# Prologue of the gated cross-attention block: order of the first loads, split load semaphores, and when the FFN weights are prepared

A Trainium2 kernel in raw Bass, reviewed for correctness before it was run.

## The reference

~~~python
import numpy as np
import jax
import jax.numpy as jnp
def _softmax(x, axis=-1):
    return jax.nn.softmax(x, axis=axis)
def _gelu(x):
    return jax.nn.gelu(x, approximate=True)
def _silu(x):
    return jax.nn.silu(x)
def _sigmoid(x):
    return jax.nn.sigmoid(x)
def _layernorm(x, axis=-1, eps=1e-05):
    m = jnp.mean(x, axis=axis, keepdims=True)
    v = jnp.var(x, axis=axis, keepdims=True)
    return (x - m) / jnp.sqrt(v + eps)
def _scatter_add(tgt, idx, src, axis=0):
    return tgt.at[idx].add(src)
def _segment_sum(src, seg, n):
    return jax.ops.segment_sum(src, seg, n)
kernel_name = 'mk_flamingo_gated_d1_seqx_r4_fa5512'
def setup_inputs(seed: int=0):
    np.random.seed(seed)
    _w = jnp.asarray
    def _rec_inputs():
        import jax
        import jax.numpy as jnp
        _rk = jax.random.key(seed)
        x = -0.0003929 + 0.9999 * jax.random.normal(jax.random.fold_in(_rk, 1), (64, 256, 256), jnp.float32)
        _lenS = 256 - jax.random.randint(jax.random.fold_in(_rk, 7), (64,), 0, max(1, 256 // 4) + 1, jnp.int32)
        _lenS2 = 77 - jax.random.randint(jax.random.fold_in(_rk, 8), (64,), 0, max(1, 77 // 4) + 1, jnp.int32)
        _ctx_1024P = jax.random.normal(jax.random.fold_in(_rk, 11), (64, 16, 256), jnp.float32)
        _ctx_1024c = jax.random.dirichlet(jax.random.fold_in(_rk, 511), 0.3 * jnp.ones((16,), jnp.float32), (64, 77))
        _ctx_1024t = jnp.einsum('bsk,bkd->bsd', _ctx_1024c, _ctx_1024P)
        _ctx_1024t = _ctx_1024t * jax.lax.rsqrt(jnp.mean(jnp.square(_ctx_1024t)) + 1e-12) * 0.953939
        ctx_1024 = 2.81802e-05 + 1.00001 * (_ctx_1024t + 0.3 * jax.random.normal(jax.random.fold_in(_rk, 611), (64, 77, 256), jnp.float32))
        _validS = jnp.arange(256)[None, :] < _lenS[:, None]
        _validS2 = jnp.arange(77)[None, :] < _lenS2[:, None]
        _causal = jnp.tril(jnp.ones((256, 256), dtype=bool))
        mask_BxSxS2_ik0 = jnp.where(jnp.broadcast_to(_validS2[:, None, :], (64, 256, 77)), 0, 1).astype(jnp.int32)
        _g = jax.random.normal(jax.random.fold_in(_rk, 9001), (2, 1), jnp.float32)
        _g = jnp.sign(_g) * jnp.maximum(jnp.abs(_g), 1.0) + (_g == 0) * 1.0
        g_xattn = _g[0]
        g_ffn = _g[1]
        return (x, ctx_1024, mask_BxSxS2_ik0, g_xattn, g_ffn)
    x, ctx_1024, mask_BxSxS2_ik0, g_xattn, g_ffn = _rec_inputs()
    def _L0_xattn_setup():
        import jax, jax.numpy as jnp
        import numpy as np
        NEG = -1000000000.0
        key = jax.random.key(seed)
        k1, k2, k3, k4 = jax.random.split(key, 4)
        B, Sq, Sk, D = (8, 512, 512, 256)
        query = jax.random.normal(k1, (B, Sq, D), dtype=jnp.float32)
        memories = jax.random.normal(k2, (B, Sk, D), dtype=jnp.float32)
        mask = jax.random.randint(k3, (B, Sq, Sk), 0, 2).astype(jnp.int32)
        W = jax.random.normal(k4, (D, D), dtype=jnp.float32) * (1.0 / np.sqrt(D))
        b = jnp.zeros((D,), dtype=jnp.float32)
        return {'query': query, 'memories': memories, 'mask': mask, 'W': W, 'b': b}
    _L0_xattn_all = _L0_xattn_setup()
    _L0_xattn_in = {k: v for k, v in _L0_xattn_all.items() if k in ('W', 'b')}
    del _L0_xattn_all
    def _L0_ffn_setup():
        import jax, jax.numpy as jnp
        import numpy as np
        key = jax.random.key(seed)
        kx, kw = jax.random.split(key)
        x = jax.random.normal(kx, (32, 1024, 256), dtype=jnp.float32)
        weight = jax.random.normal(kw, (256, 256), dtype=jnp.float32) * 0.01
        return {'x': x, 'weight': weight}
    _L0_ffn_all = _L0_ffn_setup()
    _L0_ffn_in = {k: v for k, v in _L0_ffn_all.items() if k in ('weight',)}
    del _L0_ffn_all
    return {'x': x, 'ctx_1024': ctx_1024, 'mask_BxSxS2_ik0': mask_BxSxS2_ik0, 'g_xattn': g_xattn, 'g_ffn': g_ffn, 'L0_xattn_W': _L0_xattn_in['W'], 'L0_xattn_b': _L0_xattn_in['b'], 'L0_ffn_weight': _L0_ffn_in['weight']}
def reference(x, ctx_1024, mask_BxSxS2_ik0, g_xattn, g_ffn, L0_xattn_W, L0_xattn_b, L0_ffn_weight):
    import jax
    import jax.numpy as jnp
    def _L0_xattn_ref(query, memories, mask, W, b):
        import jax, jax.numpy as jnp
        import numpy as np
        NEG = -1000000000.0
        q = jnp.einsum('bsd,od->bso', query, W) + b
        add_mask = (1.0 - mask.astype(q.dtype)) * NEG
        attn_logits = jnp.einsum('bqd,bkd->bqk', q, memories) + add_mask
        attn_weights = jax.nn.softmax(attn_logits, axis=-1)
        attn_outputs = jnp.einsum('bqk,bkd->bqd', attn_weights, memories)
        return attn_outputs
    def _L0_ffn_ref(x, weight):
        import jax, jax.numpy as jnp
        import numpy as np
        b_weight = jnp.sign(weight)
        return jnp.einsum('bsi,oi->bso', x, b_weight)
    x = x + jnp.tanh(g_xattn[0]) * _L0_xattn_ref(_layernorm(x, axis=-1), ctx_1024, mask_BxSxS2_ik0, L0_xattn_W, L0_xattn_b)
    x = x + jnp.tanh(g_ffn[0]) * _L0_ffn_ref(_layernorm(x, axis=-1), L0_ffn_weight)
    return x
_drawn_inputs = setup_inputs
def setup_inputs(seed=0):
    import zlib
    import numpy as np
    out = dict(_drawn_inputs(seed))
    spreads = {'L0_xattn_b': (0.0, 0.1)}
    factors = {}
    for name, (base, spread) in spreads.items():
        noise = np.random.default_rng([zlib.crc32(name.encode()), seed]).standard_normal(out[name].shape)
        drawn = base * np.exp(spread * noise) if base else spread * noise
        out[name] = jnp.asarray(drawn.astype(out[name].dtype))
    for name, factor in factors.items():
        out[name] = (out[name] * factor).astype(out[name].dtype)
    return out
~~~

## The kernel before

This version passed the check below.

~~~python
from contextlib import ExitStack
import concourse.bass as bass
from concourse import mybir
F32 = mybir.dt.float32
F32R = mybir.dt.float32r
I32 = mybir.dt.int32
ALU = mybir.AluOpType
ACT = mybir.ActivationFunctionType
AX = mybir.AxisListType
P = 128
R = 4
EPS = 1e-5
NEG = -1e9
DMA = 16
def flamingo_block(nc: bass.Bass, x: bass.AP, ctx: bass.AP, mask: bass.AP, g_xattn: bass.AP,
                   g_ffn: bass.AP, w_q: bass.AP, b_q: bass.AP, w_ffn: bass.AP, out: bass.AP):
    NB, S, D = x.shape
    K = ctx.shape[1]
    T = S // P
    C = D // P
    assert T == 2 and C == 2 and K <= P and NB % R == 0 and R * K <= 512 and T * D <= 512
    x_rows = x.rearrange("b (p j) d -> b p j d", j=T)
    out_rows = out.rearrange("b (p j) d -> b p j d", j=T)
    mask_rows = mask.rearrange("b (p j) k -> b p j k", j=T)
    ctx_keys = ctx.rearrange("b k d -> k b d")
    with ExitStack() as stack:
        def sb(name, shape, dt=F32):
            return stack.enter_context(nc.sbuf_tensor(name, shape, dt))
        def ps(name, shape):
            return stack.enter_context(nc.psum_tensor(name, shape, F32))
        def sem(name):
            return stack.enter_context(nc.semaphore(name))
        ident = sb("ident", [P, P])
        wq_raw = sb("wq_raw", [P, C, D])
        wq_c = sb("wq_c", [P, C, D])
        wf_raw = sb("wf_raw", [P, C, D])
        wf_pos = sb("wf_pos", [P, C, D])
        wf_sign = sb("wf_sign", [P, C, D])
        wf_c = sb("wf_c", [P, C, D])
        wf_t = sb("wf_t", [P, C, D], F32R)
        row_sum = sb("row_sum", [P, 2 * C])
        row_mean = sb("row_mean", [P, 2 * C])
        bq_col = sb("bq_col", [P, C])
        g_raw = sb("g_raw", [P, 2])
        g_tanh = sb("g_tanh", [P, 2])
        gate_attn = sb("gate_attn", [P, T])
        gate_ffn = sb("gate_ffn", [P, T])
        minus_half = sb("minus_half", [P, T])
        eps = sb("eps", [P, T])
        one = sb("one", [P, T])
        x_in = sb("x_in", [P, R, T, D])
        mask_in = sb("mask_in", [P, R, T, K], I32)
        ctx_v = sb("ctx_v", [K, R, D])
        ctx_q = sb("ctx_q", [K, R, D])
        ctx_t = sb("ctx_t", [P, C, 2, K])
        m_sb = sb("m_sb", [P, C, R, K])
        xs = sb("xs", [P, 2, T, D])
        x_t = sb("x_t", [P, 2, C, S])
        neg_mask = sb("neg_mask", [P, 2, T, K])
        neg_l = sb("neg_l", [P, 2, T, K])
        neg_max = sb("neg_max", [P, R, T])
        prob = sb("prob", [P, 2, T, K])
        prob_sum = sb("prob_sum", [P, R, T])
        recip = sb("recip", [P, R, T])
        c1 = sb("c1", [P, R, T])
        p_t = sb("p_t", [K, 2, S])
        x1 = sb("x1", [P, R, T, D])
        x1_hi = sb("x1_hi", [P, 2, C, S], F32R)
        x1_lo = sb("x1_lo", [P, 2, C, S], F32R)
        st1 = sb("st1", [P, 2, T, 6])
        mv1 = sb("mv1", [P, R, T, 2])
        ve1 = sb("ve1", [P, R, T])
        rstd1 = sb("rstd1", [P, R, T])
        mr1 = sb("mr1", [P, R, T])
        shift1 = sb("shift1", [P, R, T])
        st2 = sb("st2", [P, 2, T, 6])
        mv2 = sb("mv2", [P, R, T, 2])
        ve2 = sb("ve2", [P, R, T])
        rstd2 = sb("rstd2", [P, R, T])
        c2 = sb("c2", [P, R, T])
        ffn_scaled = sb("ffn_scaled", [P, 2, D])
        y = sb("y", [P, R, T, D])
        xt_ps = ps("xt_ps", [P, C, S])
        ctx_ps = ps("ctx_ps", [P, 512])
        l_ps = ps("l_ps", [P, 512])
        pt_ps = ps("pt_ps", [P, 512])
        pv_ps = ps("pv_ps", [P, T, D])
        x1t_ps = ps("x1t_ps", [P, C, S])
        ffn_ps = [ps(f"ffn_ps{j}", [P, 512]) for j in range(T)]
        const_loaded = sem("const_loaded")
        ident_ready = sem("ident_ready")
        half_ready = sem("half_ready")
        gate_ready = sem("gate_ready")
        tanh_ready = sem("tanh_ready")
        prep_step = sem("prep_step")
        wq_ready = sem("wq_ready")
        wf_ready = sem("wf_ready")
        wft_psum = sem("wft_psum")
        wft_ready = sem("wft_ready")
        x_loaded = [sem(f"x_loaded{r}") for r in range(R)]
        mask_loaded = [sem(f"mask_loaded{r}") for r in range(R)]
        ctxv_loaded = [sem(f"ctxv_loaded{r}") for r in range(R)]
        ctxq_loaded = [sem(f"ctxq_loaded{h}") for h in range(R // 2)]
        y_stored = [sem(f"y_stored{r}") for r in range(R)]
        stats1_part = sem("stats1_part")
        stats1_done = sem("stats1_done")
        ve1_done = sem("ve1_done")
        rstd1_done = sem("rstd1_done")
        mr1_done = sem("mr1_done")
        shift1_done = sem("shift1_done")
        xs_done = sem("xs_done")
        negmask_done = sem("negmask_done")
        xt_psum = sem("xt_psum")
        xt_done = sem("xt_done")
        l_psum = sem("l_psum")
        logits_done = sem("logits_done")
        exp_done = sem("exp_done")
        pt_psum = sem("pt_psum")
        pt_done = sem("pt_done")
        recip_done = sem("recip_done")
        c1_done = sem("c1_done")
        pv_psum = sem("pv_psum")
        x1_done = sem("x1_done")
        stats2_part = sem("stats2_part")
        stats2_done = sem("stats2_done")
        ve2_done = sem("ve2_done")
        rstd2_done = sem("rstd2_done")
        c2_done = sem("c2_done")
        x1t_psum = sem("x1t_psum")
        hi_done = sem("hi_done")
        lo_done = sem("lo_done")
        ffn_psum = sem("ffn_psum")
        ffn_scaled_done = sem("ffn_scaled_done")
        y_done = sem("y_done")
        y_last_done = sem("y_last_done")
        ctx_psum = sem("ctx_psum")
        ctx_done = sem("ctx_done")
        def at_least(eng, s, value):
            if not isinstance(value, int) or value > 0:
                eng.wait_ge(s, value)
        def landed(t0, n):
            return t0 * (DMA // R) + DMA * (n // R + 1)
        def exists(t0, n):
            return not isinstance(t0, int) or 0 <= t0 + n < NB
        FIRST = R
        LAST = NB - R
        END = NB + 3
        def pipeline(eng, slot):
            for t in range(FIRST):
                slot(t - t % R, t % R)
            with eng.Fori(FIRST // R, LAST // R) as group:
                for r in range(R):
                    slot(group * R, r)
            for t in range(LAST, END):
                slot(t - t % R, t % R)
        block = stack.enter_context(nc.Block())
        @block.sync
        def _(sp):
            def load(t0, n):
                i = n % R
                sp.dma_start(x_in[:, i], x_rows[t0 + n]).then_inc(x_loaded[i], DMA)
                sp.dma_start(mask_in[:, i], mask_rows[t0 + n]).then_inc(mask_loaded[i], DMA)
                sp.dma_start(ctx_v[:, i], ctx_keys[:, t0 + n]).then_inc(ctxv_loaded[i], DMA)
            sp.dma_start(ctx_q[:, 0:2], ctx_keys[:, 0:2]).then_inc(ctxq_loaded[0], DMA)
            sp.dma_start(wq_raw[:], w_q.rearrange("(c p) i -> p c i", c=C)).then_inc(const_loaded, DMA)
            sp.dma_start(x_in[:, 0], x_rows[0]).then_inc(x_loaded[0], DMA)
            sp.dma_start(bq_col[:], b_q.rearrange("(c p) -> p c", c=C),
                         allow_slow_non_contiguous=True).then_inc(const_loaded, DMA)
            sp.dma_start(g_raw[:, 0:1], g_xattn.partition_broadcast(P)).then_inc(const_loaded, DMA)
            sp.dma_start(g_raw[:, 1:2], g_ffn.partition_broadcast(P)).then_inc(const_loaded, DMA)
            sp.dma_start(wf_raw[:], w_ffn.rearrange("(c p) i -> p c i", c=C)).then_inc(const_loaded, DMA)
            sp.dma_start(mask_in[:, 0], mask_rows[0]).then_inc(mask_loaded[0], DMA)
            sp.dma_start(ctx_v[:, 0], ctx_keys[:, 0]).then_inc(ctxv_loaded[0], DMA)
            load(0, 1)
            sp.dma_start(ctx_q[:, 2:4], ctx_keys[:, 2:4]).then_inc(ctxq_loaded[1], DMA)
            load(0, 2)
            def slot(t0, r):
                t = t0 + r
                if r % 2 == 0 and exists(t0, r + 4):
                    sp.wait_ge(ctx_psum, 2 * t + 1)
                    sp.dma_start(ctx_q[:, r:r + 2],
                                 ctx_keys[:, bass.ds(t + 4, 2)]).then_inc(ctxq_loaded[r // 2], DMA)
                if exists(t0, r - 3):
                    i = (r - 3) % R
                    at_least(sp, y_done, t - 2)
                    at_least(sp, y_last_done, t - 2)
                    sp.dma_start(out_rows[t - 3], y[:, i]).then_inc(y_stored[i], DMA)
                if exists(t0, r + 3):
                    at_least(sp, x1_done, t)
                    at_least(sp, pv_psum, t)
                    at_least(sp, negmask_done, t)
                    load(t0, r + 3)
            pipeline(sp, slot)
            for i in range(R):
                sp.wait_ge(y_stored[i], DMA * (NB // R))
        @block.gpsimd
        def _(pool):
            pool.memset(ident[:], 0.0).then_inc(ident_ready, 1)
            pool.memset(minus_half[:], -0.5).then_inc(half_ready, 1)
            pool.memset(eps[:], EPS).then_inc(half_ready, 1)
            pool.memset(one[:], 1.0).then_inc(half_ready, 1)
            pool.wait_ge(ident_ready, 1)
            pool.affine_select(out=ident[:], in_=ident[:], compare_op=ALU.not_equal, fill=1.0, base=0,
                               pattern=[[-1, P]], channel_multiplier=1).then_inc(ident_ready, 1)
            pool.wait_ge(half_ready, 3)
            def add_eps(mv, ve, i, k, stats, ve_done):
                pool.wait_ge(stats, k)
                pool.tensor_tensor(ve[:, i], mv[:, i, :, 1], eps[:], ALU.add).then_inc(ve_done, 1)
            def power(ve, res, i, k, ve_done, res_done):
                pool.wait_ge(ve_done, k)
                pool.tensor_tensor(res[:, i], ve[:, i], minus_half[:], ALU.pow).then_inc(res_done, 1)
            def negmask(n):
                pool.tensor_scalar(neg_mask[:, n % 2], mask_in[:, n % R], -1.0, NEG, ALU.add,
                                   ALU.mult).then_inc(negmask_done, 1)
            def shift(i, k):
                pool.wait_ge(rstd1_done, k)
                pool.tensor_tensor(mr1[:, i], mv1[:, i, :, 0], rstd1[:, i], ALU.mult).then_inc(mr1_done, 1)
                pool.wait_ge(mr1_done, k)
                pool.tensor_tensor(shift1[:, i], one[:], mr1[:, i], ALU.subtract).then_inc(shift1_done, 1)
            for n in range(2):
                add_eps(mv1, ve1, n, n + 1, stats1_done, ve1_done)
                power(ve1, rstd1, n, n + 1, ve1_done, rstd1_done)
                shift(n, n + 1)
            pool.wait_ge(mask_loaded[0], DMA)
            negmask(0)
            pool.wait_ge(gate_ready, 2)
            def slot(t0, r):
                t = t0 + r
                if exists(t0, r + 1) and exists(t0, r - 1):
                    add_eps(mv1, ve1, (r + 1) % R, t + 2, stats1_done, ve1_done)
                    power(ve1, rstd1, (r + 1) % R, t + 2, ve1_done, rstd1_done)
                    shift((r + 1) % R, t + 2)
                if exists(t0, r - 3):
                    i = (r - 3) % R
                    pool.wait_ge(ffn_scaled_done, t - 2)
                    if exists(t0, r - 7):
                        pool.wait_ge(y_stored[i], landed(t0, r - 7))
                    pool.tensor_tensor(y[:, i, T - 1], ffn_scaled[:, (r - 3) % 2], x1[:, i, T - 1],
                                       ALU.add).then_inc(y_last_done, 1)
                if exists(t0, r + 1):
                    pool.wait_ge(mask_loaded[(r + 1) % R], landed(t0, r + 1))
                    at_least(pool, logits_done, t)
                if exists(t0, r - 2):
                    add_eps(mv2, ve2, (r - 2) % R, t - 1, stats2_done, ve2_done)
                if exists(t0, r + 1):
                    negmask(r + 1)
                if exists(t0, r - 2):
                    i = (r - 2) % R
                    power(ve2, rstd2, i, t - 1, ve2_done, rstd2_done)
                    pool.wait_ge(rstd2_done, t - 1)
                    pool.tensor_tensor(c2[:, i], rstd2[:, i], gate_ffn[:], ALU.mult).then_inc(c2_done, 1)
            pipeline(pool, slot)
        @block.scalar
        def _(act):
            def scale_rows(t0, n):
                i = n % R
                act.wait_ge(shift1_done, t0 + n + 1)
                act.wait_ge(x_loaded[i], landed(t0, n))
                at_least(act, xt_psum, t0 + n - 1)
                for j in range(T):
                    ins = act.activation(xs[:, n % 2, j], x_in[:, i, j], ACT.Identity,
                                         scale=rstd1[:, i, j:j + 1], bias=shift1[:, i, j:j + 1])
                ins.then_inc(xs_done, 1)
            def keys_step(count):
                act.wait_ge(ctx_psum, count)
                act.activation(ctx_t[:], ctx_ps[:, 0:C * 2 * K].rearrange("p (c b k) -> p c b k", c=C, b=2),
                               ACT.Copy).then_inc(ctx_done, 1)
            def m_step(c, pair, count):
                act.wait_ge(ctx_psum, count)
                act.activation(m_sb[:, c, 2 * pair:2 * pair + 2],
                               ctx_ps[:, 0:2 * K].rearrange("p (b k) -> p b k", b=2),
                               ACT.Copy, scale=-1.0).then_inc(ctx_done, c + 1)
            act.wait_ge(const_loaded, 5 * DMA)
            act.activation(g_tanh[:], g_raw[:], ACT.Tanh).then_inc(tanh_ready, 1)
            keys_step(1)
            m_step(0, 0, 2)
            m_step(1, 0, 4)
            scale_rows(0, 0)
            act.wait_ge(wft_psum, 1)
            for i in range(C):
                ins = act.activation(wf_t[:, i], ffn_ps[i][:, 0:D], ACT.Copy)
            ins.then_inc(wft_ready, 1)
            def slot(t0, r):
                t = t0 + r
                if exists(t0, r):
                    act.wait_ge(xt_psum, t + 1)
                    at_least(act, l_psum, t - 1)
                    act.activation(x_t[:, r % 2], xt_ps[:], ACT.Copy).then_inc(xt_done, 1)
                if r % 2 == 0 and exists(t0, r + 2):
                    keys_step(2 * t + 5)
                if r % 2 == 1 and exists(t0, r + 1):
                    m_step(1, (r // 2 + 1) % 2, 2 * t + 6)
                if exists(t0, r - 1):
                    act.wait_ge(pt_psum, t)
                    at_least(act, pv_psum, t - 2)
                    act.activation(p_t[:, (r - 1) % 2], pt_ps[0:K, 0:S], ACT.Copy).then_inc(pt_done, 1)
                if exists(t0, r - 2):
                    act.wait_ge(x1t_psum, t - 1)
                    at_least(act, ffn_psum, t - 3)
                    act.activation(x1_hi[:, r % 2], x1t_ps[:], ACT.Copy).then_inc(hi_done, 1)
                if exists(t0, r - 3):
                    act.wait_ge(c2_done, t - 2)
                    act.wait_ge(ffn_psum, t - 2)
                    at_least(act, y_last_done, t - 4)
                    act.activation(ffn_scaled[:, (r - 3) % 2], ffn_ps[T - 1][:, 0:D], ACT.Copy,
                                   scale=c2[:, (r - 3) % R, T - 1:T]).then_inc(ffn_scaled_done, 1)
                if exists(t0, r + 1):
                    scale_rows(t0, r + 1)
                if r % 2 == 0 and exists(t0, r + 2):
                    m_step(0, (r // 2 + 1) % 2, 2 * t + 6)
                if exists(t0, r):
                    act.wait_ge(logits_done, t + 1)
                    at_least(act, pt_psum, t - 1)
                    for j in range(T):
                        ins = act.activation(prob[:, r % 2, j], neg_l[:, r % 2, j], ACT.Exp, scale=-1.0,
                                             bias=neg_max[:, r, j:j + 1],
                                             accum_out=prob_sum[:, r, j:j + 1])
                    ins.then_inc(exp_done, 1)
            pipeline(act, slot)
        @block.vector
        def _(dve):
            def moments(src, st, i, n, part):
                for j in range(T):
                    ins = dve.bn_stats(st[:, n % 2, j], src[:, i, j])
                ins.then_inc(part, 1)
            def combine(st, mv, i, n, done):
                for j in range(T):
                    ins = dve.bn_aggr(mv[:, i, j], st[:, n % 2, j])
                ins.then_inc(done, 1)
            def stats1(n):
                dve.wait_ge(x_loaded[n], DMA)
                moments(x_in, st1, n, n, stats1_part)
                dve.wait_ge(stats1_part, n + 1)
                combine(st1, mv1, n, n, stats1_done)
            step = [0]
            def prepared(ins):
                step[0] += 1
                ins.then_inc(prep_step, 1)
                return step[0]
            dve.wait_ge(const_loaded, 5 * DMA)
            dve.wait_ge(prep_step, prepared(dve.tensor_reduce(row_sum[:, 0:C], wq_raw[:], AX.X, ALU.add)))
            dve.wait_ge(prep_step, prepared(dve.tensor_tensor(row_sum[:, 0:C], row_sum[:, 0:C], bq_col[:],
                                                              ALU.subtract)))
            dve.wait_ge(prep_step, prepared(dve.tensor_scalar(row_mean[:, 0:C], row_sum[:, 0:C], 1.0 / D,
                                                              None, ALU.mult)))
            for c in range(C):
                ins = dve.tensor_scalar(wq_c[:, c], wq_raw[:, c], row_mean[:, c:c + 1], None, ALU.subtract)
            ins.then_inc(wq_ready, 1)
            stats1(0)
            stats1(1)
            dve.wait_ge(prep_step, prepared(dve.tensor_scalar(wf_pos[:], wf_raw[:], 0.0, None, ALU.is_gt)))
            dve.wait_ge(prep_step, prepared(dve.tensor_scalar(wf_sign[:], wf_raw[:], 0.0, None, ALU.is_lt)))
            dve.wait_ge(prep_step, prepared(dve.tensor_tensor(wf_sign[:], wf_pos[:], wf_sign[:],
                                                              ALU.subtract)))
            dve.wait_ge(prep_step, prepared(dve.tensor_reduce(row_sum[:, C:2 * C], wf_sign[:], AX.X, ALU.add)))
            dve.wait_ge(prep_step, prepared(dve.tensor_scalar(row_mean[:, C:2 * C], row_sum[:, C:2 * C],
                                                              1.0 / D, None, ALU.mult)))
            for c in range(C):
                ins = dve.tensor_scalar(wf_c[:, c], wf_sign[:, c], row_mean[:, C + c:C + c + 1], None,
                                        ALU.subtract)
            ins.then_inc(wf_ready, 1)
            dve.wait_ge(tanh_ready, 1)
            for j in range(T):
                dve.tensor_copy(gate_attn[:, j:j + 1], g_tanh[:, 0:1])
                ins = dve.tensor_copy(gate_ffn[:, j:j + 1], g_tanh[:, 1:2])
                ins.then_inc(gate_ready, 1)
            def slot(t0, r):
                t = t0 + r
                if exists(t0, r + 1) and exists(t0, r - 1):
                    dve.wait_ge(stats1_part, t + 2)
                if exists(t0, r - 1):
                    dve.wait_ge(exp_done, t)
                    dve.reciprocal(recip[:, (r - 1) % R], prob_sum[:, (r - 1) % R]).then_inc(recip_done, 1)
                if exists(t0, r + 1) and exists(t0, r - 1):
                    combine(st1, mv1, (r + 1) % R, r + 1, stats1_done)
                if exists(t0, r - 3):
                    i = (r - 3) % R
                    dve.wait_ge(ffn_psum, t - 2)
                    dve.wait_ge(c2_done, t - 2)
                    if exists(t0, r - 7):
                        dve.wait_ge(y_stored[i], landed(t0, r - 7))
                    for j in range(T - 1):
                        ins = dve.scalar_tensor_tensor(out=y[:, i, j], in0=ffn_ps[j][:, 0:D],
                                                       scalar=c2[:, i, j:j + 1], in1=x1[:, i, j],
                                                       op0=ALU.mult, op1=ALU.add)
                    ins.then_inc(y_done, 1)
                if exists(t0, r - 2):
                    dve.wait_ge(x1_done, t - 1)
                    moments(x1, st2, (r - 2) % R, r, stats2_part)
                if exists(t0, r - 2):
                    dve.wait_ge(stats2_part, t - 1)
                    dve.wait_ge(hi_done, t - 1)
                    dve.tensor_tensor(x1_lo[:, r % 2], x1t_ps[:], x1_hi[:, r % 2].bitcast(F32),
                                      ALU.subtract).then_inc(lo_done, 1)
                    combine(st2, mv2, (r - 2) % R, r, stats2_done)
                if exists(t0, r):
                    dve.wait_ge(l_psum, t + 1)
                    dve.wait_ge(negmask_done, t + 1)
                    at_least(dve, exp_done, t - 1)
                if exists(t0, r - 1):
                    i = (r - 1) % R
                    dve.wait_ge(recip_done, t)
                    dve.tensor_tensor(c1[:, i], recip[:, i], gate_attn[:], ALU.mult).then_inc(c1_done, 1)
                if exists(t0, r):
                    for j in range(T):
                        ins = dve.tensor_tensor_reduce(out=neg_l[:, r % 2, j],
                                                       in0=l_ps[:, j * K:(j + 1) * K],
                                                       in1=neg_mask[:, r % 2, j], scale=1.0, scalar=3.0e38,
                                                       op0=ALU.add, op1=ALU.min,
                                                       accum_out=neg_max[:, r, j:j + 1])
                    ins.then_inc(logits_done, 1)
                if exists(t0, r - 1):
                    i = (r - 1) % R
                    dve.wait_ge(pv_psum, t)
                    dve.wait_ge(c1_done, t)
                    at_least(dve, y_last_done, t - 4)
                    for j in range(T):
                        ins = dve.scalar_tensor_tensor(out=x1[:, i, j], in0=pv_ps[:, j],
                                                       scalar=c1[:, i, j:j + 1], in1=x_in[:, i, j],
                                                       op0=ALU.mult, op1=ALU.add)
                    ins.then_inc(x1_done, 1)
                if exists(t0, r + 2):
                    dve.wait_ge(x_loaded[(r + 2) % R], landed(t0, r + 2))
                    moments(x_in, st1, (r + 2) % R, r, stats1_part)
            pipeline(dve, slot)
        @block.tensor
        def _(pe):
            def keys_step(pair, count):
                at_least(pe, ctx_done, count - 1)
                for c in range(C):
                    for b in range(2):
                        at = (c * 2 + b) * K
                        ins = pe.transpose(ctx_ps[:, at:at + K],
                                           ctx_q[:, 2 * pair + b, c * P:(c + 1) * P], ident[0:K, 0:K])
                ins.then_inc(ctx_psum, 1)
            def m_step(c, count):
                pe.wait_ge(ctx_done, count)
                for o in range(C):
                    ins = pe.matmul(ctx_ps[:, 0:2 * K], wq_c[:, o, c * P:(c + 1) * P],
                                    ctx_t[:, o].rearrange("p b k -> p (b k)"),
                                    start=(o == 0), stop=(o == C - 1))
                ins.then_inc(ctx_psum, c + 1)
            pe.wait_ge(ident_ready, 2)
            pe.wait_ge(ctxq_loaded[0], DMA)
            keys_step(0, 1)
            pe.wait_ge(const_loaded, 5 * DMA)
            pe.wait_ge(wq_ready, 1)
            m_step(0, 1)
            m_step(1, 2)
            pe.wait_ge(wf_ready, 1)
            for i in range(C):
                for o in range(C):
                    ins = pe.transpose(ffn_ps[i][:, o * P:(o + 1) * P], wf_c[:, o, i * P:(i + 1) * P],
                                       ident[:])
            ins.then_inc(wft_psum, 1)
            pe.wait_ge(wft_ready, 1)
            def slot(t0, r):
                t = t0 + r
                if exists(t0, r):
                    pe.wait_ge(xs_done, t + 1)
                    at_least(pe, xt_done, t)
                    for c in range(C):
                        for j in range(T):
                            ins = pe.transpose(xt_ps[:, c, j * P:(j + 1) * P],
                                               xs[:, r % 2, j, c * P:(c + 1) * P], ident[:])
                    ins.then_inc(xt_psum, 1)
                if r % 2 == 0 and exists(t0, r + 2):
                    pe.wait_ge(ctxq_loaded[(r // 2 + 1) % 2], landed(t0, r + 2))
                    keys_step((r // 2 + 1) % 2, 2 * t + 5)
                if r % 2 == 1 and exists(t0, r + 1):
                    m_step(1, 2 * t + 4)
                if exists(t0, r - 1):
                    pe.wait_ge(exp_done, t)
                    at_least(pe, pt_done, t - 1)
                    for j in range(T):
                        ins = pe.transpose(pt_ps[0:K, j * P:(j + 1) * P], prob[:, (r - 1) % 2, j], ident[:])
                    ins.then_inc(pt_psum, 1)
                if exists(t0, r - 2):
                    pe.wait_ge(x1_done, t - 1)
                    at_least(pe, lo_done, t - 2)
                    for c in range(C):
                        for j in range(T):
                            ins = pe.transpose(x1t_ps[:, c, j * P:(j + 1) * P],
                                               x1[:, (r - 2) % R, j, c * P:(c + 1) * P], ident[:])
                    ins.then_inc(x1t_psum, 1)
                if exists(t0, r):
                    pe.wait_ge(xt_done, t + 1)
                    if r % 2 == 0:
                        pe.wait_ge(ctx_done, 2 * t + 4)
                    at_least(pe, logits_done, t)
                    for j in range(T):
                        for c in range(C):
                            ins = pe.matmul(l_ps[:, j * K:(j + 1) * K],
                                            x_t[:, r % 2, c, j * P:(j + 1) * P], m_sb[:, c, r],
                                            start=(c == 0), stop=(c == C - 1))
                    ins.then_inc(l_psum, 1)
                if exists(t0, r - 1):
                    i = (r - 1) % R
                    pe.wait_ge(pt_done, t)
                    pe.wait_ge(ctxv_loaded[i], landed(t0, r - 1))
                    at_least(pe, x1_done, t - 1)
                    for j in range(T):
                        ins = pe.matmul(pv_ps[:, j], p_t[:, (r - 1) % 2, j * P:(j + 1) * P], ctx_v[:, i],
                                        start=True, stop=True)
                    ins.then_inc(pv_psum, 1)
                if r % 2 == 0 and exists(t0, r + 2):
                    m_step(0, 2 * t + 5)
                if exists(t0, r - 2):
                    pe.wait_ge(lo_done, t - 1)
                    at_least(pe, y_done, t - 2)
                    at_least(pe, ffn_scaled_done, t - 2)
                    for j in range(T):
                        for n, part in enumerate((x1_hi, x1_lo)):
                            for c in range(C):
                                ins = pe.matmul(ffn_ps[j][:, 0:D], part[:, r % 2, c, j * P:(j + 1) * P],
                                                wf_t[:, c], start=(n == 0 and c == 0),
                                                stop=(n == 1 and c == C - 1))
                    ins.then_inc(ffn_psum, 1)
            pipeline(pe, slot)
_INS = ["x", "ctx_1024", "mask_BxSxS2_ik0", "g_xattn", "g_ffn", "L0_xattn_W", "L0_xattn_b", "L0_ffn_weight"]
def kernel(**inputs):
    import numpy as _np
    import concourse.bacc as _bacc
    from concourse import mybir as _mybir
    from concourse.bass_utils import run_bass_kernel_spmd as _run
    nc = _bacc.Bacc("TRN2", target_bir_lowering=False, num_devices=1)
    arrays, args = {}, []
    for name in _INS:
        a = _np.ascontiguousarray(inputs[name])
        arrays[f"in_{name}_dram"] = a
        args.append(nc.dram_tensor(f"in_{name}_dram", a.shape, _mybir.dt.from_np(a.dtype), kind="ExternalInput").ap())
    out = nc.dram_tensor("out_0_dram", inputs["x"].shape, _mybir.dt.float32, kind="ExternalOutput").ap()
    flamingo_block(nc, *args, out)
    r = _run(nc, [arrays], core_ids=[0])
    return r.results[0]["out_0_dram"]
~~~

## The change

The change shortens the time before the first batch element enters the pipeline. The single semaphore for constants becomes three, for the query weight and bias, the gates and the FFN weight, so each consumer waits only for what it needs; the loads are reordered to bring x, ctx and W in first. First-batch statistics and row scaling move ahead of the weight work. The transposition of the FFN weights moves behind slot 0 through an `after_first` hook, and TensorE waits for the result only before the first FFN matmul, in slot 2.

~~~diff
--- before.py
+++ after.py
@@ -86,9 +86,11 @@
         pt_ps = ps("pt_ps", [P, 512])
         pv_ps = ps("pv_ps", [P, T, D])
         x1t_ps = ps("x1t_ps", [P, C, S])
         ffn_ps = [ps(f"ffn_ps{j}", [P, 512]) for j in range(T)]
-        const_loaded = sem("const_loaded")
+        wq_loaded = sem("wq_loaded")
+        gates_loaded = sem("gates_loaded")
+        wf_loaded = sem("wf_loaded")
         ident_ready = sem("ident_ready")
         half_ready = sem("half_ready")
         gate_ready = sem("gate_ready")
         tanh_ready = sem("tanh_ready")
@@ -144,11 +146,13 @@
             return not isinstance(t0, int) or 0 <= t0 + n < NB
         FIRST = R
         LAST = NB - R
         END = NB + 3
-        def pipeline(eng, slot):
+        def pipeline(eng, slot, after_first=None):
             for t in range(FIRST):
                 slot(t - t % R, t % R)
+                if t == 0 and after_first:
+                    after_first()
             with eng.Fori(FIRST // R, LAST // R) as group:
                 for r in range(R):
                     slot(group * R, r)
             for t in range(LAST, END):
@@ -160,20 +164,22 @@
                 i = n % R
                 sp.dma_start(x_in[:, i], x_rows[t0 + n]).then_inc(x_loaded[i], DMA)
                 sp.dma_start(mask_in[:, i], mask_rows[t0 + n]).then_inc(mask_loaded[i], DMA)
                 sp.dma_start(ctx_v[:, i], ctx_keys[:, t0 + n]).then_inc(ctxv_loaded[i], DMA)
+            sp.dma_start(x_in[:, 0], x_rows[0]).then_inc(x_loaded[0], DMA)
             sp.dma_start(ctx_q[:, 0:2], ctx_keys[:, 0:2]).then_inc(ctxq_loaded[0], DMA)
-            sp.dma_start(wq_raw[:], w_q.rearrange("(c p) i -> p c i", c=C)).then_inc(const_loaded, DMA)
-            sp.dma_start(x_in[:, 0], x_rows[0]).then_inc(x_loaded[0], DMA)
+            sp.dma_start(wq_raw[:], w_q.rearrange("(c p) i -> p c i", c=C)).then_inc(wq_loaded, DMA)
             sp.dma_start(bq_col[:], b_q.rearrange("(c p) -> p c", c=C),
-                         allow_slow_non_contiguous=True).then_inc(const_loaded, DMA)
-            sp.dma_start(g_raw[:, 0:1], g_xattn.partition_broadcast(P)).then_inc(const_loaded, DMA)
-            sp.dma_start(g_raw[:, 1:2], g_ffn.partition_broadcast(P)).then_inc(const_loaded, DMA)
-            sp.dma_start(wf_raw[:], w_ffn.rearrange("(c p) i -> p c i", c=C)).then_inc(const_loaded, DMA)
+                         allow_slow_non_contiguous=True).then_inc(wq_loaded, DMA)
+            sp.dma_start(x_in[:, 1], x_rows[1]).then_inc(x_loaded[1], DMA)
             sp.dma_start(mask_in[:, 0], mask_rows[0]).then_inc(mask_loaded[0], DMA)
+            sp.dma_start(g_raw[:, 0:1], g_xattn.partition_broadcast(P)).then_inc(gates_loaded, DMA)
+            sp.dma_start(g_raw[:, 1:2], g_ffn.partition_broadcast(P)).then_inc(gates_loaded, DMA)
+            sp.dma_start(wf_raw[:], w_ffn.rearrange("(c p) i -> p c i", c=C)).then_inc(wf_loaded, DMA)
+            sp.dma_start(ctx_q[:, 2:4], ctx_keys[:, 2:4]).then_inc(ctxq_loaded[1], DMA)
             sp.dma_start(ctx_v[:, 0], ctx_keys[:, 0]).then_inc(ctxv_loaded[0], DMA)
-            load(0, 1)
-            sp.dma_start(ctx_q[:, 2:4], ctx_keys[:, 2:4]).then_inc(ctxq_loaded[1], DMA)
+            sp.dma_start(mask_in[:, 1], mask_rows[1]).then_inc(mask_loaded[1], DMA)
+            sp.dma_start(ctx_v[:, 1], ctx_keys[:, 1]).then_inc(ctxv_loaded[1], DMA)
             load(0, 2)
             def slot(t0, r):
                 t = t0 + r
                 if r % 2 == 0 and exists(t0, r + 4):
@@ -269,18 +275,19 @@
                 act.wait_ge(ctx_psum, count)
                 act.activation(m_sb[:, c, 2 * pair:2 * pair + 2],
                                ctx_ps[:, 0:2 * K].rearrange("p (b k) -> p b k", b=2),
                                ACT.Copy, scale=-1.0).then_inc(ctx_done, c + 1)
-            act.wait_ge(const_loaded, 5 * DMA)
-            act.activation(g_tanh[:], g_raw[:], ACT.Tanh).then_inc(tanh_ready, 1)
             keys_step(1)
+            scale_rows(0, 0)
             m_step(0, 0, 2)
             m_step(1, 0, 4)
-            scale_rows(0, 0)
-            act.wait_ge(wft_psum, 1)
-            for i in range(C):
-                ins = act.activation(wf_t[:, i], ffn_ps[i][:, 0:D], ACT.Copy)
-            ins.then_inc(wft_ready, 1)
+            act.wait_ge(gates_loaded, 2 * DMA)
+            act.activation(g_tanh[:], g_raw[:], ACT.Tanh).then_inc(tanh_ready, 1)
+            def ffn_weights():
+                act.wait_ge(wft_psum, 1)
+                for i in range(C):
+                    ins = act.activation(wf_t[:, i], ffn_ps[i][:, 0:D], ACT.Copy)
+                ins.then_inc(wft_ready, 1)
             def slot(t0, r):
                 t = t0 + r
                 if exists(t0, r):
                     act.wait_ge(xt_psum, t + 1)
@@ -315,9 +322,9 @@
                         ins = act.activation(prob[:, r % 2, j], neg_l[:, r % 2, j], ACT.Exp, scale=-1.0,
                                              bias=neg_max[:, r, j:j + 1],
                                              accum_out=prob_sum[:, r, j:j + 1])
                     ins.then_inc(exp_done, 1)
-            pipeline(act, slot)
+            pipeline(act, slot, ffn_weights)
         @block.vector
         def _(dve):
             def moments(src, st, i, n, part):
                 for j in range(T):
@@ -336,19 +343,25 @@
             def prepared(ins):
                 step[0] += 1
                 ins.then_inc(prep_step, 1)
                 return step[0]
-            dve.wait_ge(const_loaded, 5 * DMA)
+            stats1(0)
+            dve.wait_ge(wq_loaded, 2 * DMA)
             dve.wait_ge(prep_step, prepared(dve.tensor_reduce(row_sum[:, 0:C], wq_raw[:], AX.X, ALU.add)))
             dve.wait_ge(prep_step, prepared(dve.tensor_tensor(row_sum[:, 0:C], row_sum[:, 0:C], bq_col[:],
                                                               ALU.subtract)))
             dve.wait_ge(prep_step, prepared(dve.tensor_scalar(row_mean[:, 0:C], row_sum[:, 0:C], 1.0 / D,
                                                               None, ALU.mult)))
             for c in range(C):
                 ins = dve.tensor_scalar(wq_c[:, c], wq_raw[:, c], row_mean[:, c:c + 1], None, ALU.subtract)
             ins.then_inc(wq_ready, 1)
-            stats1(0)
             stats1(1)
+            dve.wait_ge(tanh_ready, 1)
+            for j in range(T):
+                dve.tensor_copy(gate_attn[:, j:j + 1], g_tanh[:, 0:1])
+                ins = dve.tensor_copy(gate_ffn[:, j:j + 1], g_tanh[:, 1:2])
+                ins.then_inc(gate_ready, 1)
+            dve.wait_ge(wf_loaded, DMA)
             dve.wait_ge(prep_step, prepared(dve.tensor_scalar(wf_pos[:], wf_raw[:], 0.0, None, ALU.is_gt)))
             dve.wait_ge(prep_step, prepared(dve.tensor_scalar(wf_sign[:], wf_raw[:], 0.0, None, ALU.is_lt)))
             dve.wait_ge(prep_step, prepared(dve.tensor_tensor(wf_sign[:], wf_pos[:], wf_sign[:],
                                                               ALU.subtract)))
@@ -358,13 +371,8 @@
             for c in range(C):
                 ins = dve.tensor_scalar(wf_c[:, c], wf_sign[:, c], row_mean[:, C + c:C + c + 1], None,
                                         ALU.subtract)
             ins.then_inc(wf_ready, 1)
-            dve.wait_ge(tanh_ready, 1)
-            for j in range(T):
-                dve.tensor_copy(gate_attn[:, j:j + 1], g_tanh[:, 0:1])
-                ins = dve.tensor_copy(gate_ffn[:, j:j + 1], g_tanh[:, 1:2])
-                ins.then_inc(gate_ready, 1)
             def slot(t0, r):
                 t = t0 + r
                 if exists(t0, r + 1) and exists(t0, r - 1):
                     dve.wait_ge(stats1_part, t + 2)
@@ -442,19 +450,18 @@
                 ins.then_inc(ctx_psum, c + 1)
             pe.wait_ge(ident_ready, 2)
             pe.wait_ge(ctxq_loaded[0], DMA)
             keys_step(0, 1)
-            pe.wait_ge(const_loaded, 5 * DMA)
             pe.wait_ge(wq_ready, 1)
             m_step(0, 1)
             m_step(1, 2)
-            pe.wait_ge(wf_ready, 1)
-            for i in range(C):
-                for o in range(C):
-                    ins = pe.transpose(ffn_ps[i][:, o * P:(o + 1) * P], wf_c[:, o, i * P:(i + 1) * P],
-                                       ident[:])
-            ins.then_inc(wft_psum, 1)
-            pe.wait_ge(wft_ready, 1)
+            def ffn_weights():
+                pe.wait_ge(wf_ready, 1)
+                for i in range(C):
+                    for o in range(C):
+                        ins = pe.transpose(ffn_ps[i][:, o * P:(o + 1) * P], wf_c[:, o, i * P:(i + 1) * P],
+                                           ident[:])
+                ins.then_inc(wft_psum, 1)
             def slot(t0, r):
                 t = t0 + r
                 if exists(t0, r):
                     pe.wait_ge(xs_done, t + 1)
@@ -506,8 +513,10 @@
                 if r % 2 == 0 and exists(t0, r + 2):
                     m_step(0, 2 * t + 5)
                 if exists(t0, r - 2):
                     pe.wait_ge(lo_done, t - 1)
+                    if isinstance(t, int) and t == 2:
+                        pe.wait_ge(wft_ready, 1)
                     at_least(pe, y_done, t - 2)
                     at_least(pe, ffn_scaled_done, t - 2)
                     for j in range(T):
                         for n, part in enumerate((x1_hi, x1_lo)):
@@ -515,9 +524,9 @@
                                 ins = pe.matmul(ffn_ps[j][:, 0:D], part[:, r % 2, c, j * P:(j + 1) * P],
                                                 wf_t[:, c], start=(n == 0 and c == 0),
                                                 stop=(n == 1 and c == C - 1))
                     ins.then_inc(ffn_psum, 1)
-            pipeline(pe, slot)
+            pipeline(pe, slot, ffn_weights)
 _INS = ["x", "ctx_1024", "mask_BxSxS2_ik0", "g_xattn", "g_ffn", "L0_xattn_W", "L0_xattn_b", "L0_ffn_weight"]
 def kernel(**inputs):
     import numpy as _np
     import concourse.bacc as _bacc
~~~

## The check

The check is the build for the chip, then a run in the instruction-level simulator with its race detector on. The run must end, and the outputs must be finite and agree with the reference within bounds. The ways it can end:

A. it passes
B. a data race: two accesses to the same memory (SBUF, PSUM or DRAM) that nothing orders, a PSUM bank conflict among them
C. a semaphore race: a wait that different increments can meet, or an increment or clear that is not ordered with a wait and can change what the wait sees
D. deadlock or hang: instructions wait on each other for ever, whether the build finds the cycle, the simulator stops, or the run times out
E. NaN or inf turns up in an output or on the way
F. wrong values: finite, but they differ from the reference by more than the check allows
G. a read of memory that was never written or still holds another tile's data, or an access out of bounds
H. the build refuses the kernel: no space, an operand or instruction that the hardware rules do not allow, or a check of the builder such as low-precision accumulation
I. the chip stops the program with an error

## The review, before the run

**FFN weight path (most changed).** TensorE's `ffn_weights()` runs after slot 0. It waits on `wf_ready` 1, transposes into both `ffn_ps` banks and raises `wft_psum`. ScalarE's `ffn_weights()` waits on `wft_psum`, copies into `wf_t` and raises `wft_ready` on the second copy.

The next TensorE write to `ffn_ps`, and the first read of `wf_t`, is the FFN matmul guarded by `exists(t0, r - 2)`, so it first runs at t = 2. There `if isinstance(t, int) and t == 2: pe.wait_ge(wft_ready, 1)` stands before the matmuls. Slots 0..3 are unrolled with t0 = 0, so t is the plain int 2 and the wait is emitted. It orders both the `wf_t` read and the overwrite of the bank ScalarE was reading. The PSUM page of the Trainium skill says two engines in one bank and quadrant raise an error; here they never overlap. DVE and ScalarE next read `ffn_ps` in slot 3 behind `ffn_psum`.

**Deadlock, followed across engines.**
- DVE runs `stats1(0)` (needs only x 0), then wq preparation and `wq_ready`, then `stats1(1)` (needs only x 1), then waits for `tanh_ready`.
- ScalarE runs `keys_step(1)`, `scale_rows(0, 0)`, both `m_step`s, then tanh. `scale_rows` needs `shift1_done` 1 from Pool, which needs `stats1_done` 1, already given by DVE.
- The `m_step`s need TensorE, which needs `wq_ready`. DVE raises that before it blocks on `tanh_ready`, so there is no cycle.
- After tanh, DVE finishes wf preparation and raises `wf_ready`.
- TensorE slot 0 needs ScalarE's `xt_done` 1 and `ctx_done` 5, both raised early in ScalarE slot 0. ScalarE slot 0 ends on `logits_done` 1, which needs `l_psum` 1 from TensorE slot 0. TensorE then enters `ffn_weights`, and ScalarE follows. No wait points backwards.
- Pool waits for `gate_ready` 2 after `negmask(0)`. DVE slot 0 needs only `negmask_done` 1 from Pool.

**Counts.**
- `wq_loaded` gets W and bias: 32, and the wait is `2 * DMA`.
- `gates_loaded` gets two loads: 32, waited in full.
- `wf_loaded` gets one load: 16, waited in full. No wait accepts a partial sum.
- `ctx_psum` goes 1, 2, 4 in the prologue, then 5, 6 in slot 0 and 8 in slot 1. `ctx_done` goes 1, 2, 4, 5, 6, 8. Both match the waits `2 * t + 5`, `2 * t + 6` and `2 * t + 4`.

**Loads.** Every piece of the old `load(0, 1)` survives: x 1, mask 1 and ctx_v 1 are issued singly, once each. Second increments come later: x buffer 0 is reloaded in slot 1 behind `x1_done` 1, and buffer 1 in slot 2 behind `x1_done` 2. Both come after the first waits on those semaphores. `ctx_q[:, 2:4]` is reloaded behind `ctx_psum` 5.

**Removed TensorE wait.** `pe.wait_ge(const_loaded, 5 * DMA)` is gone, but TensorE reads `wq_c` (behind `wq_ready`), `ctx_q` (behind `ctxq_loaded`) and `wf_c` (behind `wf_ready`), never a raw constant.

**Same-engine hazards on DVE.** The Vector engine page says program order alone does not make a read after write safe. `gate_attn` is written earlier than before, and several `prep_step` waits on later DVE work precede its use in `c1`. `st1` slots 0 and 1 are rewritten in slots 0 and 1, again after those waits. `row_sum` and `wf_sign` keep their step-by-step waits.

**Other ScalarE order.** `ctx_t` is rewritten in slot 0 after `m_step(1, 0, 4)` saw `ctx_psum` 4, so TensorE has finished reading it. `xs[:, 0]` is rewritten only after `xt_psum` 1.

**Build and numerics.** Shapes, dtypes, the eight PSUM banks and all arithmetic are unchanged. Two semaphores are added. The hook is called once, at t == 0, on the two engines that pass it. No buffer is read before its first write.

**Least trust:** the deferred `wft_ready` wait, because it rests on a Python-time test. It closes because the first FFN matmul is exactly at t = 2.

A 94%, B 2%, C 1%, D 1%, E 0.3%, F 0.7%, G 0.3%, H 0.5%, I 0.2%
Forecast: A

## The result

The version passed the check.

## Which parts matter

Each of these was run through the same check:

- the change without its part at lines 349 to 366 (from `stats1(0)`) of the kernel before: failed with a data race ("RaceCondition: Single-core race (core 0) / READ(st1) without proper synchronization with prior op WRITE(st1) which is DVE instruction #10, but this READ is only synchronized with DVE instructions through #7. / Prior Instruction I-897 : DVE BNStats wait:S[x_loaded0]>=16 out=[dt.float32@st1_set:[[24, 128], [1, 6]]] in=[dt.float32@x_in_set:[[2048, 128], [1, 256]]] ")

## Why

Each moved piece of compute work still sits behind a wait that only its own producer can meet. One run with a part left out shows what happens to the statistics when the old call stays; the rest is read from the code.

**First statistics.** `stats1(n)` writes `st1`, raises `stats1_part` and waits with `dve.wait_ge(stats1_part, n + 1)` before `combine` reads `st1`. That holds only if `stats1(0)` and `stats1(1)` each run once, in that order. The change adds `stats1(0)` before `dve.wait_ge(wq_loaded, 2 * DMA)` and deletes the one after `wq_ready`.

The run that left out lines 349 to 366 kept the new call and the old one. It also lacked the wait on `wf_loaded` and kept the gate copies at the end. The count fits the message when instructions are numbered from 1 and waits are not counted:
- two `bn_stats` and two `bn_aggr` of the first call are #1 to #4;
- the three `prep_step` instructions are #5 to #7;
- the two `wq_c` writes are #8 and #9;
- the second call's first `bn_stats` is #10.

The second wait for 1 was already met by the first call, so `bn_aggr` could read `st1` before #10 had written it. The last real wait covered #7. This is the reported race: "synchronized with DVE instructions through #7".

**FFN weights.** DVE reads `wf_raw` only after `dve.wait_ge(wf_loaded, DMA)`. TensorE reads `wf_c` after `pe.wait_ge(wf_ready, 1)`, and ScalarE copies `ffn_ps` to `wf_t` after `wft_psum`. The first FFN matmul is guarded by `exists(t0, r - 2)`. Slots 0 to 3 are unrolled with integer `t`, so `if isinstance(t, int) and t == 2:` emits the `wft_ready` wait exactly there. The wait may not be the sole guard: TensorE waits for `xt_done` 2 in slot 1, and ScalarE raises that after its copies in program order. If ScalarE finishes in order, as the single increment on the second copy assumes, the copies are ordered before the matmul without `wft_ready` too (not run).

**Progress.** ScalarE reaches Tanh after two `m_step`s that need `wq_ready`. DVE raises `wq_ready` first and waits for `tanh_ready` only afterwards. Putting that wait before the `wq_c` work would close a cycle: DVE on Tanh, ScalarE on TensorE, TensorE on `wq_ready` (not run). The hooks come after slot 0 on both engines. DVE raises `wf_ready` before its own slot 0, so nothing waits backwards.

**Split semaphores.** `wq_loaded` and `gates_loaded` each collect two loads and are waited at `2 * DMA`; `wf_loaded` collects one. No wait can pass on part of its loads. TensorE could drop its wait on the constants because it reads none of `wq_raw`, `bq_col`, `g_raw` and `wf_raw`; it reads `wq_c` and `wf_c`, each behind its own semaphore.

**Gate copies.** DVE writes `gate_attn` earlier than before and does not wait on `gate_ready` itself. The five `prep_step` waits that follow precede its read in slot 1.

**Not settled.** No run removes the `wft_ready` wait, the `wf_loaded` wait or a hook alone. The run above named only the `st1` race, so it says nothing about the unguarded `wf_raw` read it also contained. No time was shown, so a shorter start is not established.

## On a chip

The pass shows ordering and values in the simulator; no run on a chip and no timing is shown. The Vector engine page of the Trainium skill reports that on trn2 a consecutive read after write on that engine can see stale data without a semaphore. In the code the `st1` statistics and the gate columns have waits between write and read, but whether the chip agrees in every place was not run.

## The review in hindsight

The forecast was right. Two steps carried its argument: showing that `t` is a plain integer at the first FFN matmul, so the `wft_ready` wait is really emitted, and walking DVE, ScalarE and TensorE through the prologue to see that `wq_ready` precedes the wait on `tanh_ready`.

There are two gaps. The counts cover the load semaphores, `ctx_psum` and `ctx_done`, but not `stats1_part` and `stats1_done`, although `stats1(0)` was moved. The review lists one call in its walk and later notes that `st1` is rewritten after waits. It never says that `dve.wait_ge(stats1_part, n + 1)` depends on each call running once. That is the dependency the run with a part left out broke. The review also did not see that TensorE's wait for `xt_done` 2 in slot 1 already follows ScalarE's copies in program order, so the place it trusted least probably has a second guard; no run tested it.

## What to carry to other kernels

When a block that raises a semaphore and waits for a fixed value is moved, check that the old copy is gone and count the increments again. A second copy finds its wait already met by the first, and the wait then orders nothing of the second copy, as the `st1` race shows. When one load semaphore is split, check that each consumer waits for the full sum of its own loads; the DMA page of the Trainium skill says an intermediate value does not tell which bytes have landed.
